# A change to a kernel

A Trainium2 kernel in raw Bass. Each change is traced through the code before it is run; then its result is given, and at the end why.

## The inputs

From the reference program:

~~~python
kernel_name = 'mk_seq_postln_d2_jaxref_r8_3b80ca'
~~~

The reference program's inputs, by name, type and shape:

~~~text
L0_attn_x: float32 [1, 1024, 256]
L0_attn_z: float32 [4, 256, 256]
L0_attn_W_bc: float32 [128, 256]
L0_attn_W_dt: float32 [256, 64]
L0_attn_b_dt: float32 [256]
L0_attn_A_log: float32 [256, 32]
L0_attn_D_param: float32 [256]
L0_ffn_wq_gate: int32 [704, 256]
L0_ffn_s_gate: float32 [704]
L0_ffn_wq_up: int32 [704, 256]
L0_ffn_s_up: float32 [704]
L0_ffn_wq_down: int32 [256, 704]
L0_ffn_s_down: float32 [256]
L1_attn_W_in_states: float32 [512, 256]
L1_attn_W_in_gates: float32 [512, 256]
L1_attn_conv_w: float32 [512, 4]
L1_attn_conv_b: float32 [512]
L1_attn_W_dt: float32 [128, 512]
L1_attn_W_b: float32 [16, 512]
L1_attn_W_c: float32 [16, 512]
L1_attn_W_dtproj: float32 [512, 128]
L1_attn_b_dtproj: float32 [512]
L1_attn_A_log: float32 [512, 16]
L1_attn_D: float32 [512]
L1_attn_W_out: float32 [256, 512]
L1_ffn_ln1_w: float32 [256]
L1_ffn_ln2_w: float32 [256]
L1_ffn_wq: float32 [256, 2048]
L1_ffn_wk: float32 [256, 2048]
L1_ffn_wv: float32 [256, 2048]
L1_ffn_wo: float32 [2048, 256]
L1_ffn_gate_w: float32 [16, 256]
L1_ffn_eg_w: float32 [16, 176, 256]
L1_ffn_eu_w: float32 [16, 176, 256]
L1_ffn_ed_w: float32 [16, 256, 176]
L1_ffn_sg_w: float32 [352, 256]
L1_ffn_su_w: float32 [352, 256]
L1_ffn_sd_w: float32 [256, 352]
~~~

## The kernel

This version passes the check below. Parts that the changes do not touch are left out, as marked.

~~~python
from collections import deque
from contextlib import ExitStack
from dataclasses import dataclass
from functools import partial
import numpy as np
import concourse.bass as bass
from concourse import mybir
ALU = mybir.AluOpType
ACT = mybir.ActivationFunctionType
AX = mybir.AxisListType
F32 = mybir.dt.float32
BF16 = mybir.dt.bfloat16
I32 = mybir.dt.int32
P = 128
TOKENS, DIM = 1024, 256
SIZES = (256, 256, 256, 256)
CHUNKS, LAST = len(SIZES), len(SIZES) - 1
START = [sum(SIZES[:c]) for c in range(CHUNKS)]
T, TB = max(SIZES), max(SIZES) // P
KD = DIM // P
BANK = 512
# ... lines 22 to 29 left out
HEADS, HEAD = 16, 128
EXPERTS, TOPK, EXPERT_I, SHARED_I = 16, 6, 176, 352
MT = EXPERTS * EXPERT_I // P
ST = -(-SHARED_I // P)
# ... lines 34 to 40 stand in the diff
WO_GROUP = 4
GROUPS = [list(range(i, min(i + 2, MT + ST))) for i in range(MT, MT + ST, 2)]
GROUPS += [list(range(i, min(i + 2, MT))) for i in range(0, MT, 2)]
N_GROUPS = len(GROUPS)
SHARED_GROUPS = -(-ST // 2)
ROUTED_GROUPS = N_GROUPS - SHARED_GROUPS
FETCHES = [tile for g in GROUPS for tile in g]
OWN, KV_HALVES, HEAD_SLOT = (0, 4, 5), (1, 2), 3
LENT = 2
# ... lines 50 to 55 stand in the diff
_at = 0
for _name, _n in (("b_dt0", KD), ("A_log0", KD * STATE0), ("D0", KD), ("s_gate", FT), ("s_up", FT),
                  ("s_down", KD), ("conv_w", K1 * TAPS), ("conv_b", K1), ("b_dt1", K1),
                  ("A_log1", K1 * STATE1), ("D1", K1), ("ln1", KD), ("ln2", KD)):
# ... lines 60 to 62 left out
def blocks(c):
    return SIZES[c] // P
# ... lines 65 to 72 left out
SCORED = [(c, h, qb) for c in range(CHUNKS) for h in range(HEADS) for qb in range(blocks(c))]
PRODUCTS = [(c, h, j) for c in range(CHUNKS) for h in range(HEADS) for j in range(key_groups(c))]
class Signal:
    def __init__(self, sem, per, step=1):
        self.sem, self.per, self.step = sem, per, step
    def at(self, c, i=-1):
        return (c * self.per + (i if i >= 0 else self.per + i) + 1) * self.step
class Order:
    def __init__(self, sem):
        self.sem, self.count = sem, 0
    def tick(self):
        self.count += 1
        return self.sem, 1
class Stream:
    def __init__(self, engine):
        self.engine, self.passed = engine, {}
    def wait_ge(self, signal, c, i=-1):
        self.wait_value(signal.sem, signal.at(c, i))
    def wait_value(self, sem, value):
        if value > 0 and self.passed.get(id(sem), 0) < value:
            self.passed[id(sem)] = value
            self.engine.wait_ge(sem, value)
class Idle:
    engine = None
    def nothing(self, *_):
        pass
    load = load_x = dbc = project_dt = softplus_abs = softplus_x = softplus_log = softplus_sum = chore = nothing
    fetch = decay = drive = scan = weigh = carry = add_up = skip0 = skip1 = nothing
    to_tokens = norm_stats = norm_scale = to_channels = ffn_up = ffn_down = hs = nothing
# ... lines 102 to 108 stand in the diff
@dataclass
class Stage:
    run: partial
    parts: tuple
    after: tuple = ()
    gives: tuple = ()
    bank: tuple = ()
    among: tuple = WORK
    until: tuple = ()
    lag: float = 0.2
# ... lines 119 to 125 stand in the diff
    return "dve", sum(0.155 + 0.00104 * n for n in widths)
def act(*widths):
    return "act", sum(0.16 + 0.00086 * n for n in widths)
def pool(*widths):
    return "pool", sum(0.02 + 0.00245 * n for n in widths)
# ... lines 131 to 133 left out
class Lane:
    def __init__(self, stages, bonus=0.0, window=12):
        self.stages, self.bonus, self.window = stages, bonus, window
        self.queue, self.over = deque(), False
    def candidates(self):
        while len(self.queue) < self.window and not self.over:
            stage = next(self.stages, "over")
            if stage == "over":
                self.over = True
            elif stage is None:
                break
            else:
                self.queue.append([stage, 0, 0.0])
        blocked = set()
        for entry in self.queue:
            stage, i, _ = entry
            if stage.parts[i][0] not in blocked:
                yield entry
            blocked.update(engine for engine, _ in stage.parts[i:])
    def emitted(self, entry, over):
        entry[1] += 1
        entry[2] = over
        if entry[1] == len(entry[0].parts):
            self.queue.remove(entry)
class Units:
    def __init__(self, p, reached):
        self.p, self.reached, self.order, self.next = p, reached, [], [(0, 0), (0, 0)]
# ... lines 161 to 279 left out
class Chain:
# ... lines 281 to 285 left out
        p, size, layer = self.p, SIZES[c], min(g, 1)
# ... lines 287 to 293 left out
        before = (("decays", b, layer), ("drives", b, layer)) if b >= 0 else ()
# ... lines 295 to 311 left out
        after = (("out", c - 2),) if j == 2 and c > 1 else ()
# ... lines 313 to 322 left out
        size, n = SIZES[c], blocks(c)
# ... lines 324 to 358 left out
        size, n = SIZES[c], blocks(c)
# ... lines 360 to 365 left out
        yield from self.normalize(c, 2)
    def second(self):
        for c in range(CHUNKS):
# ... lines 369 to 375 stand in the diff
        yield Stage(partial(p.load, i), (DMA,), (("scan", i + 1),), (("in", i),), lag=6.0)
def chore_lane(p):
    for i, us in enumerate((1.8, 1.0, 1.2, 0.5)):
        yield Stage(partial(p.chore, i), (("dve", us),), (("in", (FFN_LOADS if i < 3 else MAMBA_LOADS) - 1),),
                    (("adjusted", i),))
class Attention:
    def __init__(self, p):
        self.p = p
# ... lines 384 to 391 stand in the diff
        if c:
            free = (("raised", c - 1, N_GROUPS - 1),) if r else (("qk_mm", c - 1, HEADS - 1), ("v_mm", c - 1, HEADS - 1))
        yield Stage(partial(p.rms_square, c, r), (act(*[DIM + 200] * n),), (given, *free), (("squared", c, r),),
# ... lines 395 to 399 left out
    def into_heads(self):
        p = self.p
        for c in range(CHUNKS):
            for h in range(HEADS):
                if h == 0:
                    yield from self.rms(c, 0, ("x3", c))
                bc, bh = divmod(c * HEADS + h - 4, HEADS)
# ... lines 407 to 412 left out
    def kv_free(self, c, h):
        bc, bh = divmod(c * HEADS + h - 3, HEADS)
        free = (("av", bc, bh),) if bc >= 0 else ()
# ... lines 416 to 420 left out
    def projections(self):
        p = self.p
        for c in range(CHUNKS):
            size, n = SIZES[c], blocks(c)
            for h in range(HEADS):
# ... lines 426 to 428 left out
                bc, bh = divmod(c * HEADS + h - 2, HEADS)
# ... lines 430 to 433 left out
    def scores(self):
        p = self.p
        for u, (c, h, qb) in enumerate(SCORED):
# ... lines 437 to 440 left out
            bc, bh = divmod(c * HEADS + h - 4, HEADS)
# ... lines 442 to 476 left out
    def results(self):
        p = self.p
        for c in range(CHUNKS):
            n, size = blocks(c), SIZES[c]
            for h in range(HEADS):
                yield Stage(partial(p.invert, c, h), (dve(2),), (("probs", c, h, n - 1),), (("inverse", c, h),))
                bc, bh = divmod(c * HEADS + h - 2, HEADS)
                free = (("aoT", bc, bh),) if bc >= 0 else ()
                yield Stage(partial(p.even_out, c, h), (act(*[HEAD + 100] * n),),
                            (("av", c, h), ("inverse", c, h), *free), (("evened", c, h),))
                bc, bh = divmod(c * HEADS + h - 4, HEADS)
                free = (("x4", bc, bh // WO_GROUP),) if bc >= 0 else ()
                yield Stage(partial(p.turn_out, c, h), (pe_turn(n), act(size)), (("evened", c, h), *free),
                            (("aoT", c, h),), ("out", c, h))
                if h % WO_GROUP == WO_GROUP - 1:
                    g = h // WO_GROUP
                    free = (("out", c - 1),) if c and g == 0 else ()
# ... lines 494 to 509 left out
    def routing(self):
        p = self.p
        for c in range(CHUNKS):
            n, size, last = blocks(c), SIZES[c], ("x4", c, HEADS // WO_GROUP - 1)
            yield from self.rms(c, 1, last)
            yield Stage(partial(p.residual, c), (pool(n * DIM),), (last, ("scaled", c, 1)), (("residual", c),))
            yield Stage(partial(p.route, c), (pe(*[2 * EXPERTS] * 2 * n), dve(32, 32), act(32)), (("hT", c, 1),),
# ... lines 517 to 525 stand in the diff
            for g, tiles in enumerate(GROUPS):
                width = len(tiles) * SIZES[c]
                free = (("down", c, g - 3),) if g >= 3 else ()
                yield Stage(partial(p.up_gate, c, g), (pe(width, width), act(width), dve(width)),
                            (("hT", c, 1), *[("expert", c, FETCH_OF[tile]) for tile in tiles], *free),
                            (("hidden", c, g),), ("moe_gate", c, g), ANY)
                yield Stage(partial(p.up, c, g), (pe(width, width), dve(width)),
                            (("hidden", c, g),), (("raised", c, g),), ("moe_up", c, g), ANY)
    def weighed(self):
        p = self.p
# ... lines 536 to 543 stand in the diff
            n = blocks(c)
            for g, tiles in enumerate(GROUPS):
                done = "raised" if g < SHARED_GROUPS else "weighted"
                yield Stage(partial(p.down, c, g), (pe(*[DIM] * len(tiles) * n),), ((done, c, g),),
                            (("down", c, g),), ("acc", c) if g == 0 else (), until=("moe", c) if g == 0 else ())
            yield Stage(partial(p.finish_sum, c), (("dve", 1.0 + 0.85 * n), POOL_POWER),
                        (("down", c, N_GROUPS - 1), ("residual", c)), (("moe", c), ("out_rstd", c)))
            yield Stage(partial(p.finish, c), (dve(*[DIM] * n),), (("out_rstd", c),), (("out", c),), holder=(c, 2))
            yield Stage(partial(p.store, c), (DMA,), (("out", c),), (("hn", c, 2),), lag=4.0)
EARLIER = {"pe": 0.0, "dve": 0.4, "act": 0.0, "pool": 1.0, "sp": 1.0}
LOADED = {("first",): 5.5}
def weave(p):
# ... lines 556 to 562 left out
    while True:
# ... lines 564 to 592 left out
        _, start, lane, entry, place = best
        stage, i, _ = entry
# ... lines 595 to 608 left out
        over = start + us
# ... lines 610 to 630 left out
        self.bank, self.order, self.users, self.holders = weave(Idle())
# ... lines 632 to 639 left out
def spans(c, j):
    found = []
    for i, kb in enumerate(group_keys(c, j)):
        for qb in queries_of(c, kb):
            lo = i * SIZES[c] + qb * P
# ... lines 645 to 649 left out
def build_program(nc, d, out):
    ctx = ExitStack()
    with ctx:
        def sb(name, shape, dt=F32):
            return ctx.enter_context(nc.sbuf_tensor(name, shape, dt))
        def many(name, n, shape, dt=F32):
            return [sb(f"{name}{i}", shape, dt) for i in range(n)]
        def semaphore(name):
            return ctx.enter_context(nc.semaphore(name))
        def signal(name, per, step=1):
            return Signal(semaphore(name), per, step)
# ... lines 661 to 668 left out
        def bank_of(*use):
            return shared[plan.bank[use]]
        cols = sb("cols", [P, NCOLS])
        ident = sb("ident", [P, P])
# ... lines 673 to 679 stand in the diff
        d0_plus1 = sb("d0_plus1", [P, KD])
        half_d1 = sb("half_d1", [P, K1])
        half_b1 = sb("half_sg", [P, FT])
# ... lines 683 to 696 left out
        def col(name, i=0, rows=P):
            at, _ = COLS[name]
# ... lines 699 to 715 left out
        rows = many("bc_rows", ROWS, [P, 2, T])
# ... lines 717 to 723 left out
        w_o = sb("w_o", [P, HEADS, DIM])
        head_w = many("streamed_w", 4, [P, 3 * DIM])
        kv = many("kv", 3, [P, 2, TOKENS])
        q = many("qT", 2, [P, T])
        probs = many("probs", PROBS, [P, TOKENS])
        pt = many("probsT", 2, [P, 2 * T])
        ao = many("ao", 2, [P, TB, HEAD])
        aot = many("aoT", WO_GROUP, [P, T])
# ... lines 732 to 739 stand in the diff
            if i in OWN:
                return own_w[OWN.index(i)][:, :]
            if i == HEAD_SLOT:
                return head_w[LENT][:, :]
            at = KV_HALVES.index(i) * 3 * DIM
# ... lines 745 to 750 stand in the diff
            at = 2 * n * START[c]
            return bc_dram[layer][at:at + 2 * n * SIZES[c]].rearrange("(n k t) -> n k t", n=n, k=2)
        first_in = semaphore("first_in")
        ffn_in = semaphore("ffn_in")
        mamba_in = semaphore("mamba_in")
        moe_in = semaphore("moe_in")
        FIRST_IN, FFN_IN, MAMBA_IN, MOE_IN = 4 * 16, 3 * 16, 4 * 16, 6 * 16
        zeroed = Signal(semaphore("zeroed"), 5)
        a_raised = Signal(semaphore("a_raised"), 2)
        a_ready = Signal(semaphore("a_ready"), 3)
        halved = Signal(semaphore("halved"), 3)
        adjusted = Signal(semaphore("weights_adjusted"), 4)
        rows_in = [semaphore(f"rows_in{i}") for i in range(len(rows))]
        decayed = semaphore("decayed")
        driven = semaphore("driven")
        scanned = semaphore("scanned")
        weighed = semaphore("weighed")
        carried = semaphore("carried")
        added = semaphore("added")
        summed = semaphore("summed")
        skipped0 = signal("skipped0", KD)
        skipped1 = signal("skipped1", K1)
        x0_in = [Signal(semaphore(f"x0_in{i}"), 1, 16) for i in range(2)]
# ... lines 774 to 819 left out
        kv_in = [semaphore(f"kv_in{i}") for i in range(len(kv))]
# ... lines 821 to 826 left out
        score_mm = semaphore("score_mm")
        neg_max = semaphore("neg_max")
        exped = semaphore("exped")
        inverted = signal("inverted", HEADS)
        turn_mm = semaphore("turn_mm")
        pt_scalar = semaphore("pt_moved_scalar")
        pt_vector = semaphore("pt_moved_vector")
        av_mm = semaphore("av_mm")
# ... lines 835 to 840 left out
        router_mm = signal("router_mm", 1)
        logits_ready = signal("logits_ready", 1)
        logits_exped = signal("logits_exped", 1)
# ... lines 844 to 855 stand in the diff
        final_var = signal("final_var", 1)
        final_rstd = signal("final_rstd", 1)
        final_normed = signal("final_normed", 1)
        written = signal("written", 1, 16)
        def wait_unit(e, sem, c, layer, k=-1):
# ... lines 861 to 868 left out
        def wait_slot_free(e, c, layer, k):
            before = plan.unit[c, layer, k] - len(state)
            if before >= 0:
                bc, bl, bk = plan.order[before]
                if bc == 0:
                    e.wait_value(summed, plan.sum_of[bc, bl, bk] + 1)
                else:
                    e.wait_value(added, plan.add_of[bc, bl, bk + (bk % STATES[bl] == 0)] + 1)
# ... lines 877 to 886 left out
        def wait_rows(e, g):
            e.wait_value(rows_in[g % len(rows)], (g // len(rows) + 1) * 16)
# ... lines 889 to 894 left out
        def wait_scratch(e, *user):
            at = plan.users.index(user)
# ... lines 897 to 928 left out
        def wait_pt_free(e, c, h, j):
            n = turns(c, h, j) - 2
            e.wait_value(av_mm, n)
            e.wait_ge(split_ready, c - 1)
# ... lines 933 to 939 left out
        def wait_kv_free(e, c, h):
            bc, bh = divmod(head(c, h) - len(kv), HEADS)
            if bc < 0:
                return
            e.wait_value(av_mm, turns(bc, bh, key_groups(bc) - 1))
            if bc < LAST:
                e.wait_ge(kv_stored[bh % 2], bc, bh // 2)
            if bh == HEADS - 1:
                for i in KV_HALVES:
                    e.wait_ge(moe_down, bc, last_in(i))
        def wait_probs_free(e, c, h, qb):
            u = scores(c, h, qb) - 1 - len(probs)
            if u >= 0:
                bc, bh, _ = SCORED[u]
                e.wait_value(turn_mm, turns(bc, bh, key_groups(bc) - 1))
        def wait_hn_free(e, *holder):
            at = plan.holders.index(holder)
            if at:
                c, kind = plan.holders[at - 1]
                e.wait_ge((*rms_mm, written)[kind], c)
        def wait_head_w(e, c, h):
# ... lines 961 to 966 stand in the diff
            return t.rearrange("p (a b) -> p a b", b=size)
        class Sync(Idle):
            engine = "sp"
            def __init__(self, e):
                self.e, self.dma = e, e.engine.dma_start
            def begin(self):
                for tile, name in ((cols[:, :], "cols"), (w_bc0[:, :, :], "w_bc0"), (w_dt0[:, :], "w_dt0"),
                                   (ident[:, :], "ident")):
                    self.dma(tile, d[name]).then_inc(first_in, 16)
            def load_x(self, c):
                e, x0 = self.e, x0s[c % 2]
                e.wait_ge(skipped0, c - 2)
                self.dma(x0[:, :, 0:SIZES[c]], d["x0T"][:, :, START[c]:START[c] + SIZES[c]]).then_inc(x0_in[c % 2].sem, 16)
            def load(self, i):
# ... lines 981 to 987 stand in the diff
                    to = words[name][:, :].bitcast(I32)
                else:
                    to = w_dtproj[:, :]
                loaded = ffn_in if i < FFN_LOADS else mamba_in if i < MAMBA_LOADS else moe_in
                self.dma(to, d[name]).then_inc(loaded, 16)
            def fetch(self, g, c, layer, k):
                e = self.e
                e.wait_value(weighed, g - len(rows) + 1)
                e.wait_ge(rows_stored[layer], c)
                src = bc_of(layer, c)[part_of(layer, k)[1]].partition_broadcast(P)
                self.dma(rows[g % len(rows)][:, :, 0:SIZES[c]], src).then_inc(rows_in[g % len(rows)], 16)
            def fetch_head(self, c, h):
                e = self.e
                bc, bh = divmod(head(c, h) - 4, HEADS)
                if bc >= 0:
                    e.wait_ge(qk_mm, bc, bh)
                    e.wait_ge(v_mm, bc, bh)
                if h == LENT:
                    e.wait_ge(moe_down, c - 1, last_in(HEAD_SLOT))
                self.dma(head_w[h % 4][:, :], d["w_head"][h]).then_inc(head_in[h % 4].sem, 16)
            def place(self, c, h):
# ... lines 1009 to 1013 left out
                self.dma(kv[kv_slot(c, h)][:, :, 0:START[c]],
                         kv_dram[h, :, :, 0:START[c]]).then_inc(kv_in[kv_slot(c, h)], 16)
            def fetch_expert(self, c, n):
# ... lines 1017 to 1023 left out
                    if c < LAST:
                        e.wait_ge(kv_stored[(HEADS - 1) % 2], c)
                else:
                    e.wait_ge(qk_mm, c, HEADS - 4 + LENT)
# ... lines 1028 to 1033 stand in the diff
                         hn[:, 0:blocks(c), :]).then_inc(written.sem, 16)
            def end(self):
                for signal_ in (rows_stored[0], rows_stored[1], written):
                    self.e.wait_ge(signal_, LAST)
                for signal_ in kv_stored:
                    self.e.wait_ge(signal_, LAST - 1)
        class Tensor(Idle):
# ... lines 1041 to 1044 left out
            def take_bank(self, i, sem, value):
                if i in self.free:
                    self.e.wait_value(*self.free[i])
                self.free[i] = (sem, value)
                return shared[i]
            def take(self, use, signal_, c, n=-1):
                return self.take_bank(plan.bank[use], signal_.sem, signal_.at(c, n))
            def project(self, to, weights, moving):
                instruction = None
                for k, (weight, m) in enumerate(zip(weights, moving)):
                    instruction = self.matmul(to, weight, m, start=k == 0, stop=k == len(weights) - 1)
                return instruction
# ... lines 1057 to 1061 left out
            def add_up(self, g, c, layer, k):
# ... lines 1063 to 1068 left out
                e.wait_value(weighed, g + 1)
                tiles = slot_of(c, layer, k)
                to = sum_of(c, layer, half)
# ... lines 1072 to 1082 left out
            def project_dt(self, c):
# ... lines 1084 to 1086 left out
                for k in range(KD):
                    mm = self.project(b[:, k * size:(k + 1) * size], [w_dt0[:, k * P:(k + 1) * P]],
                                      [dbc[0:RANK0, 0:size]])
                mm.then_inc(dt_mm.sem, 1)
            def to_tokens(self, c, j):
                self.e.wait_ge((skipped0, ffn_added, mamba_added)[j], c)
                b = self.take(("tok", c, j), normed, c, j)
                src = by_tile(s[:, 0:KD * SIZES[c]], SIZES[c]) if j else sum0[:, :, 0:SIZES[c]]
# ... lines 1095 to 1102 left out
            def ffn_up(self, c, i):
# ... lines 1104 to 1107 left out
                for j, weight in enumerate((w_gate0, w_up0)):
                    mm = self.project(b[0:n, j * size:(j + 1) * size],
# ... lines 1110 to 1179 left out
            def make_qk(self, c, h):
# ... lines 1181 to 1184 left out
                for j in range(2):
                    mm = self.project(b[:, j * size:(j + 1) * size],
# ... lines 1187 to 1189 left out
            def score(self, c, h, qb):
# ... lines 1191 to 1196 left out
                sides, to = score_bank(c, h, qb)
# ... lines 1198 to 1200 left out
                for at in range(0, n_keys, BANK):
                    upto = min(at + BANK, n_keys)
# ... lines 1203 to 1214 left out
            def apply(self, c, h, j):
# ... lines 1216 to 1222 left out
                for i, kb in enumerate(group_keys(c, j)):
                    for qb in queries_of(c, kb):
                        at = i * SIZES[c] + qb * P
                        mm = self.matmul(b[:, qb * HEAD:(qb + 1) * HEAD], moving[:, at:at + P],
                                         tile[:, 1, kb * HEAD:(kb + 1) * HEAD], start=kb == 0 and qb == 0,
                                         stop=kb == START[c] // P + qb, skip_group_check=True)
                mm.then_inc(av_mm, 1)
            def turn_out(self, c, h):
                self.e.wait_ge(ao_ready, c, h)
                b = self.take(("out", c, h), aot_ready, c, h)
                self.turned(b, [(tb * P, ao[h % 2][:, tb, :]) for tb in range(blocks(c))]).then_inc(out_mm.sem, 1)
            def project_out(self, c, g):
                e = self.e
                e.wait_ge(aot_ready, c, (g + 1) * WO_GROUP - 1)
                e.wait_value(moe_in, MOE_IN)
                b = self.take(("wo", c, g), x4_ready, c, g)
                heads = range(g * WO_GROUP, (g + 1) * WO_GROUP)
                for tb in range(blocks(c)):
                    mm = self.project(b[:, tb * DIM:(tb + 1) * DIM],
                                      [aot[head(c, h) % len(aot)][:, tb * P:(tb + 1) * P] for h in heads],
                                      [w_o[:, h, :] for h in heads])
                mm.then_inc(wo_mm.sem, 1)
            def route(self, c):
                e, hT = self.e, hTs[1]
                e.wait_ge(hT_ready[1], c)
                e.wait_value(moe_in, MOE_IN)
                b = self.take(("route", c), logits_ready, c)
                for tb in range(blocks(c)):
                    mm = self.project(b[:, tb * EXPERTS:(tb + 1) * EXPERTS],
                                      [hT[:, k, tb * P:(tb + 1) * P] for k in range(KD)],
                                      [w_router[:, k, :] for k in range(KD)])
                mm.then_inc(router_mm.sem, 1)
# ... lines 1255 to 1263 stand in the diff
                e.wait_ge(hT_ready[1], c)
                for i, tile in enumerate(GROUPS[g]):
                    n = FETCH_OF[tile]
                    wait_expert_w(e, c, n)
                    weight = slot(c, n)
                    mm = self.project(b[:, i * size:(i + 1) * size],
                                      [weight[:, (j * KD + k) * P:(j * KD + k + 1) * P] for k in range(KD)],
                                      [hT[:, k, 0:size] for k in range(KD)])
                return mm
            def up_gate(self, c, g):
                b = self.take(("moe_gate", c, g), moe_gated, c, g)
                self.hidden(b, c, g, 0).then_inc(moe_gate_mm.sem, 1)
# ... lines 1276 to 1291 stand in the diff
                    e.wait_ge(moe_up, c, g)
                else:
                    e.wait_ge(moe_weighed, c, g - SHARED_GROUPS)
                if g == 0:
                    self.take(("acc", c), moe_added, c)
                b = bank_of("acc", c)
                for i, tile in enumerate(GROUPS[g]):
                    n = FETCH_OF[tile]
                    for tb in range(blocks(c)):
                        at = i * size + tb * P
                        mm = self.matmul(b[:, tb * DIM:(tb + 1) * DIM], hh[g % len(hh)][:, at:at + P],
# ... lines 1303 to 1305 left out
                mm.then_inc(moe_down.sem, 1)
        class Scalar(Idle):
# ... lines 1308 to 1310 left out
            def begin(self):
                self.e.wait_value(first_in, FIRST_IN)
                for tile, name, n in ((a0, "A_log0", STATE0), (a1, "A_log1", STATE1)):
                    at, size = COLS[name]
                    self.activation(tile[:, :, :], cols[:, at:at + size].rearrange("p (k n) -> p k n", n=n),
                                    ACT.Exp).then_inc(a_raised.sem, 1)
            def decay(self, g, c, layer, k):
# ... lines 1318 to 1321 left out
                if before >= 0:
# ... lines 1323 to 1325 left out
                    else:
                        e.wait_value(weighed, before + 1)
                to = unit_bank(g, size)
# ... lines 1329 to 1446 left out
            def make_qk(self, c, h):
# ... lines 1448 to 1450 left out
                bc, bh = divmod(head(c, h) - len(q), HEADS)
# ... lines 1452 to 1457 left out
                if c < LAST:
# ... lines 1459 to 1464 left out
                    self.dma(kv_dram[h, :, :, START[c]:START[c] + size],
                             tile[:, :, START[c]:START[c] + size]).then_inc(kv_stored[h % 2].sem, 16)
# ... lines 1467 to 1475 left out
            def turn(self, c, h, j):
# ... lines 1477 to 1481 left out
                src, dst = bank_of("turn", c, h, j), pt_of(c, h, j)
# ... lines 1483 to 1485 left out
            def even_out(self, c, h):
# ... lines 1487 to 1489 left out
                e.wait_ge(out_mm, *divmod(head(c, h) - len(ao), HEADS))
# ... lines 1491 to 1494 left out
            def turn_out(self, c, h):
                e, g = self.e, head(c, h)
                e.wait_ge(out_mm, c, h)
                bc, bh = divmod(g - len(aot), HEADS)
                e.wait_ge(wo_mm, bc, bh // WO_GROUP)
                self.activation(aot[g % len(aot)][:, 0:SIZES[c]], bank_of("out", c, h)[:, 0:SIZES[c]],
                                ACT.Copy).then_inc(aot_ready.sem, 1)
            def route(self, c):
                e, ex = self.e, route[:, 0, 0:blocks(c), :]
                e.wait_ge(logits_ready, c)
                self.activation(ex, ex, ACT.Exp).then_inc(logits_exped.sem, 1)
# ... lines 1506 to 1514 stand in the diff
                if g >= len(hh):
                    e.wait_ge(moe_down, c, g - len(hh))
                else:
                    e.wait_ge(moe_down, c - 1)
                self.activation(hh[g % len(hh)][:, 0:upto], bank_of("moe_gate", c, g)[:, 0:upto], ACT.Tanh,
                                scale=0.5).then_inc(moe_tanh.sem, 1)
        class Vector(Idle):
# ... lines 1522 to 1526 left out
            def settle(self):
                self.e.wait_value(self.order.sem, self.order.count)
            def begin(self):
# ... lines 1530 to 1534 left out
                memset(route[:, :, :, :], 0.0).then_inc(zeroed.sem, 1)
                for i, tile in enumerate((a0, a1)):
                    e.wait_ge(a_raised, 0, i)
                    self.ts(tile[:, :, :], tile[:, :, :], -1.0, None, ALU.mult).then_inc(a_ready.sem, 1)
                e.wait_value(first_in, FIRST_IN)
                at = {name: slice(lo, lo + n) for name, (lo, n) in COLS.items()}
                self.ts(d0_plus1[:, :], cols[:, at["D0"]], 1.0, None, ALU.add).then_inc(a_ready.sem, 1)
                self.ts(half_d1[:, :], cols[:, at["D1"]], 0.5, None, ALU.mult).then_inc(halved.sem, 1)
                self.ts(half_b1[:, :], cols[:, at["s_gate"]], 0.5, None, ALU.mult).then_inc(halved.sem, 1)
                self.stt(gate_up[:, :], cols[:, at["s_gate"]], 0.5, cols[:, at["s_up"]], ALU.mult,
                         ALU.mult).then_inc(halved.sem, 1)
                e.wait_ge(zeroed, 0)
            def chore(self, i):
                e = self.e
                if i < 3:
                    e.wait_value(ffn_in, FFN_IN)
# ... lines 1551 to 1553 left out
                elif i == 3:
                    e.wait_value(mamba_in, MAMBA_IN)
# ... lines 1556 to 1691 left out
            def gate(self, c, g):
                e, size = self.e, SIZES[c]
                to = gate[:, 2 * g:2 * g + 2, 0:size]
# ... lines 1695 to 1703 left out
            def project_y(self, c):
                e, upto, size = self.e, KD * SIZES[c], SIZES[c]
# ... lines 1706 to 1709 left out
            def rms_mean(self, c, r):
                e, st, n = self.e, stats_b[r], blocks(c)
                e.wait_ge(squared[r], c)
                self.ts(st[:, 0:n, 1], st[:, 0:n, 0], 1.0 / DIM, RMS_EPS, ALU.mult, ALU.add).then_inc(mean_sq[r].sem, 1)
# ... lines 1714 to 1719 left out
            def score(self, c, h, qb):
# ... lines 1721 to 1724 left out
                e.wait_ge(ao_ready, *divmod(head(c, h) - len(soft), HEADS))
# ... lines 1726 to 1731 left out
            def turn(self, c, h, j):
# ... lines 1733 to 1737 left out
                src, dst = bank_of("turn", c, h, j), pt_of(c, h, j)
# ... lines 1739 to 1741 left out
            def project_out(self, c, g):
                e, n = self.e, blocks(c)
                e.wait_ge(wo_mm, c, g)
                if g == 0:
                    e.wait_ge(final_normed, c - 1)
                else:
# ... lines 1748 to 1763 stand in the diff
                self.settle()
                self.tt(ex, logits, self.over(c, small[0]), ALU.subtract).then_inc(logits_ready.sem, 1)
# ... lines 1766 to 1772 stand in the diff
                self.settle()
                e.engine.reciprocal(small[1], small[1]).then_inc(*self.order.tick())
                self.settle()
                tt(prob, ex, self.over(c, small[1]), ALU.mult).then_inc(*self.order.tick())
                mine = prob.unsqueeze(3).to_broadcast(pairs_shape)
                other = prob.unsqueeze(2).to_broadcast(pairs_shape)
# ... lines 1779 to 1783 left out
                e.wait_value(moe_in, MOE_IN)
                self.settle()
                tt(above, other, mine, ALU.is_gt).then_inc(*self.order.tick())
                tt(equal, other, mine, ALU.is_equal).then_inc(*self.order.tick())
                self.settle()
                tt(equal, equal, before, ALU.mult).then_inc(*self.order.tick())
                self.settle()
                tt(above, above, equal, ALU.add).then_inc(*self.order.tick())
                self.settle()
# ... lines 1793 to 1799 stand in the diff
                self.settle()
                tt(chosen, prob, keep, ALU.mult).then_inc(*self.order.tick())
                self.settle()
                total(small[2], chosen, AX.X).then_inc(*self.order.tick())
# ... lines 1804 to 1819 stand in the diff
                e.wait_ge(moe_tanh, c, g)
                self.stt(to, to, 1.0, bank_of("moe_gate", c, g)[:, 0:upto], ALU.add,
                         ALU.mult).then_inc(moe_gated.sem, 1)
            def up(self, c, g):
                e, upto = self.e, len(GROUPS[g]) * SIZES[c]
                to = hh[g % len(hh)][:, 0:upto]
                e.wait_ge(moe_gated, c, g)
                e.wait_ge(moe_up_mm, c, g)
                self.stt(to, bank_of("moe_up", c, g)[:, 0:upto], 0.5, to, ALU.mult, ALU.mult).then_inc(moe_up.sem, 1)
            def weigh_up(self, c, g):
                if g < SHARED_GROUPS:
                    return
# ... lines 1832 to 1839 stand in the diff
                e.wait_ge(residual, c)
                self.tt(flat(x4[:, 0:n, :]), bank_of("acc", c)[:, 0:n * DIM], flat(x3[c % 2][:, 0:n, :]),
                        ALU.add).then_inc(moe_added.sem, 1)
                e.wait_ge(moe_added, c)
                self.statistics([x4[:, tb, :] for tb in range(n)], st).then_inc(final_var.sem, 1)
            def finish(self, c):
# ... lines 1846 to 1849 left out
                self.scaled([hn[:, tb, :] for tb in range(n)], x, st).then_inc(final_normed.sem, 1)
        class Pool(Idle):
# ... lines 1852 to 1854 left out
            def drive(self, g, c, layer, k):
# ... lines 1856 to 1859 left out
                self.tt(drive[g % len(drive)][:, :, 0:size], w_of(layer, c)[:, PAIR * half:PAIR * (half + 1), 0:size],
                        rows_of(g, c, 0), ALU.mult).then_inc(driven, 1)
            def add_up(self, g, c, layer, k):
# ... lines 1863 to 1865 left out
                e.wait_value(weighed, g + 1)
                to = sum_of(c, layer, half)
# ... lines 1868 to 1878 left out
                self.tt(to, so_far, slot_of(c, layer, k), ALU.add).then_inc(added, 1)
# ... lines 1880 to 1908 left out
def tiles_of(a, rows=P):
# ... lines 1910 to 1913 left out
def columns(a):
    t = tiles_of(a)
    return t.reshape(P, -1)
def halves(a):
    bits = np.ascontiguousarray(a, np.float32).view(np.uint32)
    bits = ((bits + 0x7FFF + ((bits >> 16) & 1)) >> 16).astype(np.uint16)
    return np.ascontiguousarray(bits).view(np.int32)
def kernel(**inputs):
# ... lines 1922 to 1933 left out
    def moe_tiles(gate, up, down):
        def in_tiles(w):
            w = tiles_of(w)
            return w.reshape(P, -1, KD, P).transpose(1, 3, 2, 0).reshape(-1, P, KD * P)
        return np.concatenate([in_tiles(gate), in_tiles(up), tiles_of(down).swapaxes(0, 1)], axis=2)
    w_moe = np.concatenate([
# ... lines 1940 to 1947 stand in the diff
    earlier = np.tile((e[None, :] < e[:, None]).astype(np.float32).reshape(1, -1), (P, 1))
    arrays = {
        "x0T": tiles_of(a["L0_attn_x"][0].T),
        "cols": np.concatenate([columns(per_partition[n]) for n in COLS], axis=1),
        "w_bc0": tiles_of(a["L0_attn_W_bc"].T),
        "w_dt0": a["L0_attn_W_dt"].T,
# ... lines 1954 to 1959 left out
        "w_out1": tiles_of(a["L1_attn_W_out"].T),
        "w_router": tiles_of(a["L1_ffn_gate_w"].T),
        "w_head": qkv,
        "w_o": tiles_of(a["L1_ffn_wo"]),
        "w_moe": w_moe,
        "ident": np.eye(P, dtype=np.float32),
# ... lines 1966 to 1972 stand in the diff
    dram = {k: nc.dram_tensor(f"in_{k}", list(v.shape), mybir.dt.from_np(v.dtype), kind="ExternalInput").ap()
            for k, v in arrays.items()}
    out = nc.dram_tensor("out", [TOKENS, DIM], F32, kind="ExternalOutput").ap()
    build_program(nc, dram, out)
    r = run(nc, [{f"in_{k}": v for k, v in arrays.items()}], core_ids=[0])
    return r.results[0]["out"].reshape(1, TOKENS, DIM)
~~~

## The check

Each version is built for the chip and then run in the instruction-level simulator with its race detector on. The run must end, and the outputs must be finite and agree with the reference within bounds. A version can fail by a data race, a semaphore race, a deadlock, NaN or inf, wrong values, a read of memory that it has not written, or a refusal by the build. The simulator fills memory that was never written with NaN and refuses most reads of bytes that still belong to an earlier tile.

## Change 1, to the kernel above

~~~diff
--- before.py
+++ after.py
@@ -34,7 +34,6 @@
 LN_EPS, RMS_EPS = 1e-5, 1e-6
 SCALE = 1.0 / float(np.sqrt(np.float32(HEAD)))
 MASKED = -1e9
-PARTS = 3
 UNITS = (STATE0, STATE1 * HALVES1)
 STATES = (STATE0, STATE1)
 SCAN_BANKS, DRIVES, SLOTS, ROWS, PROBS = 3, 3, 3, 5, 4
@@ -50,6 +49,11 @@
 DEPTH = len(OWN) + len(KV_HALVES) + 1
 GROUP_OF = [g for g, tiles in enumerate(GROUPS) for _ in tiles]
 FETCH_OF = {tile: n for n, tile in enumerate(FETCHES)}
+CW = 2
+CW_ROWS = [[(i, e, max(e * EXPERT_I - tile * P, 0), min((e + 1) * EXPERT_I - tile * P, P))
+            for i, tile in enumerate(tiles) for e in range(EXPERTS)
+            if e * EXPERT_I < (tile + 1) * P and (e + 1) * EXPERT_I > tile * P]
+           for tiles in GROUPS[SHARED_GROUPS:]]
 def last_in(slot):
     return GROUP_OF[max(range(slot, len(FETCHES), DEPTH))]
 COLS = {}
@@ -102,7 +106,7 @@
     conv_taps = conv_silu = x_proj = project_delta = gate = gate_y = project_y = nothing
     fetch_head = rms_square = rms_mean = rms_scale = rms_turn = residual = place = make_v = make_qk = nothing
     score = invert = turn = apply = even_out = turn_out = project_out = nothing
-    fetch_expert = store = route = route_rank = route_pick = turn_weights = up_gate = up = weigh_up = down = nothing
+    fetch_expert = fetch_weights = store = route = route_rank = route_pick = turn_weights = up_gate = up = weigh_up = down = nothing
     finish_sum = finish = nothing
 SCORES, WORK, WIDE, ANY = ((0,), (1,)), ((2,), (3,), (4,)), ((0, 1),), ((0,), (1,), (2,), (3,), (4,))
 SCANS, WIDE_SCANS = ((5,), (6,), (7,)), ((5, 6),)
@@ -119,7 +123,7 @@
     user: tuple = ()
     holder: tuple = ()
 def pe(*columns):
-    return "pe", sum(0.018 + 0.00175 * n for n in columns)
+    return "pe", sum(0.025 + 0.0019 * n for n in columns)
 def pe_turn(n):
     return "pe", 0.13 * n
 def dve(*widths):
@@ -369,7 +373,7 @@
             yield from self.between(c)
             yield from self.behind(c)
 LOADS = ("wq_gate", "wq_up", "wq_down", "w_in1", "w_x1", "w_dtproj", "w_out1", "w_router", "earlier", "mask_b",
-         "ident_b", "spread_b", "w_o")
+         "ident_b", "w_o")
 FFN_LOADS, MAMBA_LOADS = 3, 7
 def load_lane(p):
     for i in range(len(LOADS)):
@@ -384,8 +388,9 @@
     def lanes(self):
         return [Lane(self.into_heads(), 0.4, 8), Lane(self.projections(), 0.4, 8), Lane(self.scores(), 0.5, 6),
                 Lane(self.products(), 0.6, 8), Lane(self.results(), 0.7, 8), Lane(self.experts(), 0.3, 2),
-                Lane(self.routing(), 0.8, 8), Lane(self.hidden(), 0.5, 6), Lane(self.weighed(), 0.6, 4),
-                Lane(self.sums(), 0.7, 6)]
+                Lane(self.routing(), 0.8, 8), Lane(self.weights(), 0.8, 2),
+                Lane(self.hidden(), 0.5, 6),
+                Lane(self.weighed(), 0.6, 4), Lane(self.sums(), 0.7, 6)]
     def rms(self, c, r, given):
         p, size, n = self.p, SIZES[c], blocks(c)
         free = ()
@@ -517,9 +522,17 @@
                         (("logits", c),), ("route", c))
             yield Stage(partial(p.route_rank, c), (dve(32, 2, 32, *[512] * n * 2),),
                         (("logits", c), ("av", c, HEADS - 1)), (("ranked", c),))
-            yield Stage(partial(p.route_pick, c), (dve(512, *[40] * 10),), (("ranked", c),), (("split", c),))
+            yield Stage(partial(p.route_pick, c), (dve(512, *[40] * 5),), (("ranked", c),), (("split", c),))
             yield Stage(partial(p.turn_weights, c), (pe(40 * n), act(size)), (("split", c),), (("cwT", c),),
-                        ("weights", c), ANY)
+                        ("weights", c), ANY, lag=2.5)
+    def weights(self):
+        p = self.p
+        for c in range(CHUNKS):
+            for r, rows in enumerate(CW_ROWS):
+                bc, br = divmod(c * ROUTED_GROUPS + r - CW, ROUTED_GROUPS)
+                free = (("weighted", bc, SHARED_GROUPS + br),) if bc >= 0 else ()
+                yield Stage(partial(p.fetch_weights, c, r), (("sp", 0.1 * len(rows)),), (("cwT", c), *free),
+                            (("cw", c, r),), lag=4.0)
     def hidden(self):
         p = self.p
         for c in range(CHUNKS):
@@ -536,8 +549,8 @@
         for c in range(CHUNKS):
             for g in range(SHARED_GROUPS, N_GROUPS):
                 width = len(GROUPS[g]) * SIZES[c]
-                yield Stage(partial(p.weigh_up, c, g), (pe(width // 2), dve(width)), (("cwT", c), ("raised", c, g)),
-                            (("weighted", c, g),), ("moe_weigh", c, g), ANY)
+                yield Stage(partial(p.weigh_up, c, g), (dve(width),),
+                            (("cw", c, g - SHARED_GROUPS), ("raised", c, g)), (("weighted", c, g),))
     def sums(self):
         p = self.p
         for c in range(CHUNKS):
@@ -673,7 +686,6 @@
         ident_b = sb("ident_b", [P, P], BF16)
         mask_b = sb("mask_b", [P, P], BF16)
         earlier = sb("earlier", [P, EXPERTS * EXPERTS], BF16)
-        spread_b = sb("spread_b", [PARTS * EXPERTS, MT * P], BF16)
         neg_half = sb("neg_half", [P, TB])
         a0 = sb("a0", [P, KD, STATE0])
         a1 = sb("a1", [P, K1, STATE1])
@@ -732,8 +744,8 @@
         soft = many("soft", 4, [P, 3, TB])
         hh = many("hh", 3, [P, 2 * T])
         route = sb("route", [P, 8, TB, EXPERTS])
-        cw_b = sb("cw_b", [P, TB, PARTS * EXPERTS], BF16)
-        cwT_b = sb("cwT_b", [PARTS * EXPERTS, T], BF16)
+        cwT = sb("cwT", [EXPERTS, T])
+        cw_rows = many("cw_rows", CW, [P, 2, T])
         own_w = many("expert_w", len(OWN), [P, 3 * DIM])
         def slot(c, n):
             i = n % DEPTH
@@ -745,6 +757,7 @@
             return flat(kv[kv_slot(c, HEADS - 1)][:, :, :])[:, at:at + 3 * DIM]
         bc_dram = [nc.dram_tensor(f"bc_rows_{i}", [2 * TOKENS * n], F32, kind="Internal").ap()
                    for i, n in enumerate(STATES)]
+        cw_dram = nc.dram_tensor("cw", [EXPERTS, TOKENS], F32, kind="Internal").ap()
         kv_dram = nc.dram_tensor("kv_past", [HEADS, P, 2, TOKENS], F32, kind="Internal").ap()
         def bc_of(layer, c):
             n = STATES[layer]
@@ -844,12 +857,13 @@
         split_ready = signal("split_ready", 1)
         cwT_mm = signal("cwT_mm", 1)
         cw_ready = signal("cw_ready", 1)
+        cw_stored = signal("cw_stored", 1, 16)
+        cw_in = [semaphore(f"cw_in{i}") for i in range(CW)]
         moe_gate_mm = signal("moe_gate_mm", N_GROUPS)
         moe_up_mm = signal("moe_up_mm", N_GROUPS)
         moe_tanh = signal("moe_tanh", N_GROUPS)
         moe_gated = signal("moe_gated", N_GROUPS)
         moe_up = signal("moe_up", N_GROUPS)
-        weigh_mm = signal("weigh_mm", ROUTED_GROUPS)
         moe_weighed = signal("moe_weighed", ROUTED_GROUPS)
         moe_down = signal("moe_down", N_GROUPS)
         moe_added = signal("moe_added", 1)
@@ -961,6 +975,15 @@
             e.wait_ge(head_in[h % 4], c, h // 4)
         def wait_expert_w(e, c, n):
             e.wait_ge(slot_in[n % DEPTH], c, n // DEPTH)
+        def cw_loads(c, r):
+            n = c * ROUTED_GROUPS + r
+            return sum(len(CW_ROWS[i % ROUTED_GROUPS]) for i in range(n % CW, n + 1, CW))
+        def cw_at(c, r):
+            return (c * ROUTED_GROUPS + r) % CW
+        def routing_of(c):
+            n = blocks(c)
+            return [route[:, i, 0:n, :] for i in range(5)] + [[route[:, 6, i, 0:n] for i in range(TB)]
+                                                              + [route[:, 7, i, 0:n] for i in range(TB)]]
         def flat(t):
             return t.rearrange("p a b -> p (a b)")
         def by_tile(t, size):
@@ -981,7 +1004,7 @@
                 name = LOADS[i]
                 whole = {"wq_gate": wq_gate, "wq_up": wq_up, "wq_down": wq_down, "w_in1": w_in1, "w_x1": w_x1,
                          "w_out1": w_out1, "w_router": w_router, "w_o": w_o}
-                words = {"earlier": earlier, "mask_b": mask_b, "ident_b": ident_b, "spread_b": spread_b}
+                words = {"earlier": earlier, "mask_b": mask_b, "ident_b": ident_b}
                 if name in whole:
                     to = whole[name][:, :, :]
                 elif name in words:
@@ -1028,6 +1051,14 @@
                     e.wait_ge(v_mm, c, HEADS - 4 + LENT)
                     e.wait_ge(moe_down, c - 1, last_in(i))
                 self.dma(slot(c, n), d["w_moe"][FETCHES[n]]).then_inc(slot_in[i].sem, 16)
+            def fetch_weights(self, c, r):
+                e, at = self.e, cw_at(c, r)
+                bc, br = divmod(c * ROUTED_GROUPS + r - CW, ROUTED_GROUPS)
+                e.wait_ge(moe_weighed, bc, br)
+                e.wait_ge(cw_stored, c)
+                for i, expert, lo, hi in CW_ROWS[r]:
+                    src = cw_dram[expert, START[c]:START[c] + SIZES[c]].partition_broadcast(hi - lo)
+                    self.dma(cw_rows[at][lo:hi, i, 0:SIZES[c]], src).then_inc(cw_in[at], 16)
             def store(self, c):
                 self.e.wait_ge(final_normed, c)
                 self.dma(out[START[c]:START[c] + SIZES[c], :].rearrange("(a p) d -> p a d", p=P),
@@ -1255,9 +1286,9 @@
             def turn_weights(self, c):
                 self.e.wait_ge(split_ready, c)
                 b = self.take(("weights", c), cw_ready, c)
-                to = b[0:PARTS * EXPERTS, 0:SIZES[c] // 2].bitcast(BF16)
+                _, _, _, _, cw, _ = routing_of(c)
                 for tb in range(blocks(c)):
-                    mm = self.transpose(to[:, tb * P:(tb + 1) * P], cw_b[:, tb, :], ident_b[:, :])
+                    mm = self.transpose(b[0:EXPERTS, tb * P:(tb + 1) * P], cw[:, tb, :], ident[:, :])
                 mm.then_inc(cwT_mm.sem, 1)
             def hidden(self, b, c, g, j):
                 e, size, hT = self.e, SIZES[c], hTs[1]
@@ -1276,16 +1307,6 @@
             def up(self, c, g):
                 b = self.take(("moe_up", c, g), moe_up, c, g)
                 self.hidden(b, c, g, 1).then_inc(moe_up_mm.sem, 1)
-            def weigh_up(self, c, g):
-                if g < SHARED_GROUPS:
-                    return
-                size = SIZES[c]
-                self.e.wait_ge(cw_ready, c)
-                b = self.take(("moe_weigh", c, g), moe_weighed, c, g - SHARED_GROUPS)
-                for i, tile in enumerate(GROUPS[g]):
-                    mm = self.project(b[:, i * size:(i + 1) * size], [spread_b[:, tile * P:(tile + 1) * P]],
-                                      [cwT_b[:, 0:size]])
-                mm.then_inc(weigh_mm.sem, 1)
             def down(self, c, g):
                 e, size = self.e, SIZES[c]
                 if g < SHARED_GROUPS:
@@ -1506,9 +1527,11 @@
             def turn_weights(self, c):
                 e, size = self.e, SIZES[c]
                 e.wait_ge(cwT_mm, c)
-                e.wait_ge(weigh_mm, c - 1)
-                src = bank_of("weights", c)[0:PARTS * EXPERTS, 0:size // 2].bitcast(BF16)
-                self.activation(cwT_b[:, 0:size], src, ACT.Copy).then_inc(cw_ready.sem, 1)
+                e.wait_ge(cw_stored, c - 1)
+                self.activation(cwT[:, 0:size], bank_of("weights", c)[0:EXPERTS, 0:size],
+                                ACT.Copy).then_inc(cw_ready.sem, 1)
+                e.wait_ge(cw_ready, c)
+                self.dma(cw_dram[:, START[c]:START[c] + size], cwT[:, 0:size]).then_inc(cw_stored.sem, 16)
             def up_gate(self, c, g):
                 e, upto = self.e, len(GROUPS[g]) * SIZES[c]
                 e.wait_ge(moe_gate_mm, c, g)
@@ -1748,16 +1771,12 @@
                     e.wait_ge(x4_ready, c, g - 1)
                 x, b = (x4 if g else x3[c % 2]), bank_of("wo", c, g)
                 self.tt(flat(x4[:, 0:n, :]), b[:, 0:n * DIM], flat(x[:, 0:n, :]), ALU.add).then_inc(x4_ready.sem, 1)
-            def routing(self, c):
-                n = blocks(c)
-                return [route[:, i, 0:n, :] for i in range(5)] + [[route[:, 6, i, 0:n] for i in range(TB)]
-                                                                  + [route[:, 7, i, 0:n] for i in range(TB)]]
             def over(self, c, a):
                 return a.unsqueeze(2).to_broadcast([P, blocks(c), EXPERTS])
             def route(self, c):
                 e, n = self.e, blocks(c)
                 logits = bank_of("route", c)[:, 0:n * EXPERTS].rearrange("p (a b) -> p a b", b=EXPERTS)
-                ex, _, _, _, _, small = self.routing(c)
+                ex, _, _, _, _, small = routing_of(c)
                 e.wait_ge(router_mm, c)
                 e.wait_ge(split_ready, c - 1)
                 e.engine.reduce_max(small[0], logits, AX.X).then_inc(*self.order.tick())
@@ -1766,7 +1785,7 @@
             def route_rank(self, c):
                 e, tt, n = self.e, self.tt, blocks(c)
                 pairs_shape = [P, n, EXPERTS, EXPERTS]
-                ex, prob, keep, _, _, small = self.routing(c)
+                ex, prob, keep, _, _, small = routing_of(c)
                 total = e.engine.reduce_sum
                 e.wait_ge(logits_exped, c)
                 total(small[1], ex, AX.X).then_inc(*self.order.tick())
@@ -1793,7 +1812,7 @@
                 total(keep, above, AX.X).then_inc(*self.order.tick())
             def route_pick(self, c):
                 e, tt, ts, n = self.e, self.tt, self.ts, blocks(c)
-                _, prob, keep, chosen, cw, small = self.routing(c)
+                _, prob, keep, chosen, cw, small = routing_of(c)
                 total = e.engine.reduce_sum
                 self.settle()
                 ts(keep, keep, TOPK - 0.5, None, ALU.is_lt).then_inc(*self.order.tick())
@@ -1804,16 +1823,7 @@
                 self.settle()
                 e.engine.reciprocal(small[3], small[2]).then_inc(*self.order.tick())
                 self.settle()
-                tt(cw, chosen, self.over(c, small[3]), ALU.mult).then_inc(*self.order.tick())
-                for part in range(PARTS):
-                    here = cw_b[:, 0:n, part * EXPERTS:(part + 1) * EXPERTS]
-                    self.settle()
-                    if part < PARTS - 1:
-                        self.copy(here, cw).then_inc(*self.order.tick())
-                        self.settle()
-                        tt(cw, cw, here, ALU.subtract).then_inc(*self.order.tick())
-                    else:
-                        self.copy(here, cw).then_inc(split_ready.sem, 1)
+                tt(cw, chosen, self.over(c, small[3]), ALU.mult).then_inc(split_ready.sem, 1)
             def up_gate(self, c, g):
                 e, upto = self.e, len(GROUPS[g]) * SIZES[c]
                 to = hh[g % len(hh)][:, 0:upto]
@@ -1832,8 +1842,11 @@
                 e, upto = self.e, len(GROUPS[g]) * SIZES[c]
                 to = hh[g % len(hh)][:, 0:upto]
                 e.wait_ge(moe_up, c, g)
-                e.wait_ge(weigh_mm, c, g - SHARED_GROUPS)
-                self.tt(to, to, bank_of("moe_weigh", c, g)[:, 0:upto], ALU.mult).then_inc(moe_weighed.sem, 1)
+                r = g - SHARED_GROUPS
+                e.wait_value(cw_in[cw_at(c, r)], 16 * cw_loads(c, r))
+                size = SIZES[c]
+                self.tt(by_tile(to, size), by_tile(to, size), cw_rows[cw_at(c, r)][:, 0:len(GROUPS[g]), 0:size],
+                        ALU.mult).then_inc(moe_weighed.sem, 1)
             def finish_sum(self, c):
                 e, st, n = self.e, stats_b[2], blocks(c)
                 e.wait_ge(moe_down, c)
@@ -1940,8 +1953,6 @@
         moe_tiles(a["L1_ffn_eg_w"].reshape(-1, DIM), a["L1_ffn_eu_w"].reshape(-1, DIM),
                   a["L1_ffn_ed_w"].swapaxes(1, 2).reshape(-1, DIM)),
         moe_tiles(a["L1_ffn_sg_w"], a["L1_ffn_su_w"], a["L1_ffn_sd_w"].T)])
-    owner = np.arange(MT * P) // EXPERT_I
-    spread = np.tile((np.arange(EXPERTS)[:, None] == owner[None, :]).astype(np.float32), (PARTS, 1))
     token = np.arange(P)
     mask = np.where(token[None, :] > token[:, None], np.float32(MASKED), np.float32(0))
     e = np.arange(EXPERTS)
@@ -1966,7 +1977,6 @@
         "ident_b": halves(np.eye(P, dtype=np.float32)),
         "mask_b": halves(mask),
         "earlier": halves(earlier),
-        "spread_b": halves(spread),
     }
     arrays = {k: np.ascontiguousarray(v) for k, v in arrays.items()}
     nc = bacc.Bacc("TRN2", target_bir_lowering=False, num_devices=1, dynamic_dma_scratch_size=1024)
~~~

### Trace

1. Inventory, in diff order.
 - `PARTS` goes. `CW`, `CW_ROWS` and the Idle name `fetch_weights` arrive.
 - The `pe` cost constants change, which affects only the plan.
 - `LOADS` loses "spread_b".
 - A lane `weights()` is added. The `route_pick`, `turn_weights` and `weigh_up` stages are altered, and the bank use ("moe_weigh", c, g) goes.
 - SBUF: `spread_b`, `cw_b` and `cwT_b` go. `cwT` [16, 256] and two `cw_rows` [128, 2, 256] arrive. DRAM gains `cw_dram` [16, 1024].
 - Semaphores: `cw_stored` and `cw_in[0..1]` arrive, and `weigh_mm` goes.
 - Helpers `cw_loads`, `cw_at` and `routing_of` are added.
 - Sync: `words` shrinks and `fetch_weights` is added.
 - Tensor: `turn_weights` transposes fp32 `cw`, and `weigh_up` is removed.
 - Scalar: `turn_weights` copies and then stores to DRAM.
 - Vector: `routing` becomes `routing_of`, the three-way split goes, and `weigh_up` reads `cw_rows`.
 - Host: `spread` and its array go.

2. `CW_ROWS` by hand. MT = 16*176/128 = 22 and ST = 3. The shared groups are [22,23] and [24], so SHARED_GROUPS = 2, ROUTED_GROUPS = 11, N_GROUPS = 13. First routed group [0,1]: tile 0 gives (0, 0, 0, 128). Tile 1 covers rows 128 to 255, expert 0 gives (1, 0, 0, 48) and expert 1 gives (1, 1, 48, 128). Middle group [10,11]: tile 10 covers 1280 to 1407; expert 7 spans 1232 to 1407 and gives (0, 7, 0, 128), and tile 11 starts at 1408 = 8*176, giving (1, 8, 0, 128). Last group [20,21]: tile 21 covers 2688 to 2815, expert 15 starts at 2640, giving (1, 15, 0, 128). Every row of both tiles is written, so no unwritten bytes reach the multiply.

3. Does a `cw_rows` slot get overwritten while Vector reads it? For n = c*11 + r, the fetch waits `moe_weighed` for n - 2, the last user of the same slot. For n = 0, divmod(-2, 11) = (-1, 9), whose value is -1, so no wait is needed. For c = 1, r = 0, n = 11 uses slot 1 and waits for n = 9, which is slot 1. The slot is free in each case.

4. Can `cw_in` be met by the wrong increments? `cw_loads(0, 0)` = 3, so the target is 48 after three DMAs of 16. `cw_loads(0, 2)` adds the count of group 2 to those 3. No DMA of the next fill on that semaphore starts before `moe_weighed` of the earlier one, which itself passed the full count. Several DMAs of one fill share the semaphore, but only their full sum is awaited, and the Trainium skill's DMA page says the full increment means that the data has landed. This closes.

5. `cwT` and the DRAM trip. Scalar waits `cwT_mm`, waits `cw_stored` for c - 1, copies, increments `cw_ready`, waits on `cw_ready`, then starts the DMA. SP waits `cw_stored` at 16*(c+1) before reading `cw_dram[expert, START[c]:...]`. Reads follow writes, and chunks occupy disjoint columns.

6. The transpose. The operand `cw[:, tb, :]` is [128, 16] fp32 with `ident` fp32, into `b[0:16, tb*128:(tb+1)*128]` of a PSUM bank; 256 columns * 4 bytes = 1024 bytes, inside 2 KiB. `cw` is written by the multiply that now increments `split_ready`, and Tensor waits for that. The next overwrite of `cw` follows `router_mm` of chunk c + 1, and PE issues that after `turn_weights(c)`, both belonging to the one `routing` lane. The TensorE page states that matmuls complete in program order, so the read is over.

7. Removed waits. With `weigh_mm` gone, no printed wait names it. `down` still waits `moe_weighed`. `weigh_up` waits `moe_up` and then `cw_in`. Space: 5632 + 192 + 512 bytes leave and 1024 + 4096 arrive, so the total shrinks.

8. `LOADS` is a counted table, so its semaphores need a recount. Before: indices 0 to 2 go to `ffn_in` (3 loads, 48), 3 to 6 to `mamba_in` (4 loads, 64), and 7 to 12 are "w_router", "earlier", "mask_b", "ident_b", "spread_b", "w_o", six loads to `moe_in`, matching `MOE_IN = 6 * 16` = 96.
 After: indices 7 to 11 are "w_router", "earlier", "mask_b", "ident_b", "w_o", five loads. `load_lane` runs `range(len(LOADS))` = 12 trips, and `self.dma(to, d[name]).then_inc(loaded, 16)` gives `moe_in` 5*16 = 80.

9. Is `MOE_IN` changed anywhere? The line `FIRST_IN, FFN_IN, MAMBA_IN, MOE_IN = 4 * 16, 3 * 16, 4 * 16, 6 * 16` lies between the hunk ending at `n = STATES[layer]` and the hunk beginning at `split_ready`; no hunk contains it. It stays 96. Could another instruction supply the missing 16? The six earlier loads filled the constant exactly, and no added line increments `moe_in`; the new DMAs increment `cw_in`, `cw_stored` only.

10. Who waits? `project_out`: `e.wait_value(moe_in, MOE_IN)` on Tensor before the first output projection. `route` on Tensor and `route_rank` on Vector wait for the same value. `wait_value` emits the wait whenever its value exceeds what that stream has passed, so the first such wait on PE asks for 96 with the semaphore stopped at 80. PE stops for good, `x4_ready` and the rest never come, and SP's final wait on `written` never passes.

11. Weighing. The new weight path through DRAM traces clean in slots, counts and orders, and nothing printed suggests a build refusal or an earlier race. The stale 96 against a reachable 80 is certain on every schedule and is met before the new weight path runs. The forecast is a hang on `moe_in`.

Verdict before the run: it deadlocks (chance of passing: 3 in 100).

### Result

The version deadlocked.

~~~text
DeadlockException: Deadlock detected!
simulate(): machine quiescent with 22 timeline(s) still parked — deadlock:
  core 0 I-13591: parked on SemWait { wait: SyncWait { sync_type: semaphore, id: 116, ant_name: Some("scanned"), wait_mode: sem_ge_imm, wait_value: Some(96), wait_reg: None }, receive_overhead_ns: 35 }
  core 0 I-1608: parked on SemWait { wait: SyncWait { sync_type: semaphore, id: 103, ant_name: Some("moe_in"), wait_mode: sem_ge_imm, wait_value: Some(96), wait_reg: None }, receive_overhead_ns: 12 }
  core 0 I-280: parked on SemWait { wait: SyncWait { sync_type: semaphore, id: 117, ant_name: Some("weighed"), wait_mode: sem_ge_imm, wait_value: Some(96), wait_reg: None }, receive_overhead_ns: 0 }
  core 0 I-6346: parked on SemWait { wait: SyncWait { sync_type: semaphore, id: 203, ant_name: Some("neg_max"), wait_mode: sem_ge_imm, wait_value: Some(1), wait_reg: None }, receive_overhead_ns: 8 }
[cut]
~~~

## Trying a fix

Steps 8 to 10 found this fault: the message's `moe_in` wait for 96 is `MOE_IN = 6 * 16`, while five loads now raise the semaphore to 80. The waits shown on `scanned`, `weighed` and `neg_max` likely follow from it; the message is cut. The constant has to count five loads.

~~~diff
--- before.py
+++ after.py
@@ -768,5 +768,5 @@
         mamba_in = semaphore("mamba_in")
         moe_in = semaphore("moe_in")
-        FIRST_IN, FFN_IN, MAMBA_IN, MOE_IN = 4 * 16, 3 * 16, 4 * 16, 6 * 16
+        FIRST_IN, FFN_IN, MAMBA_IN, MOE_IN = 4 * 16, 3 * 16, 4 * 16, 5 * 16
         zeroed = Signal(semaphore("zeroed"), 5)
         a_raised = Signal(semaphore("a_raised"), 2)
~~~

With `MOE_IN` at 80, all five loads have landed when a wait on `moe_in` passes, and the value is reachable. `FFN_LOADS` and `MAMBA_LOADS` index entries before the removed one, so they stand. The risk is the path through `cw_dram` and `cw_rows`, which the hang kept from running: several loads share one `cw_in` semaphore, and its order against `moe_weighed` is unproved. Its slots and counts trace clean. Chance of passing: 82 in 100.

The patched version passed the check.

The run confirms that a target of 80 ends the hang and that nothing behind it fails in the simulator; the patched version was not run on a chip. The patch cures the fault: every wait on `moe_in` still covers all five loads. It gives up no part of the change. The try called the order of `cw_in` against `moe_weighed` unproved, but the printed lines give it: `weigh_up` waits for the full `cw_in` count of a fill before it raises `moe_weighed`, and `fetch_weights` waits for that `moe_weighed` before it starts the next fill of the same slot. That the waits on `scanned`, `weighed` and `neg_max` followed from this one rests on left-out lines, though the run fits it.

## Why change 1 failed

The rule comes from the code: a wait value must not exceed the sum of all increments that can reach its semaphore. A chip would hang too, because nothing there adds the missing 16; the Trainium skill's page on debugging hangs lists unsatisfiable semaphore waits as a cause. Before the change "spread_b" was one of six loads on `moe_in`, and six loads matched the constant.

The trace in hindsight. The forecast was right. Steps 8 and 9 decided it, and both hold. Step 10 names `project_out`, `route` and `route_rank` as waiters. The message has "neg_max" parked at 1, so the stop came before the first row maximum, likely at an earlier `moe_in` wait in left-out lines of the score path. The patched version settles, for the simulator, the doubts closed in steps 2 to 7 on `cw_rows`, `cw_in`, `cwT`, the transpose and space, since all of that code is in it unchanged.

To carry over. When a change removes or adds a load in a list whose completions share one semaphore, recount the increments on that semaphore and compare them with every constant that waits for their sum, also where the diff does not touch the constant.
